# A change to a kernel

A Trainium2 kernel in raw Bass. Each change is traced through the code before it is run; then its result is given, and at the end why.

## The inputs

From the reference program:

~~~python
kernel_name = 'mk_xattn_ffn_d1_seqx_r8_f5f931'
~~~

The reference program's inputs, by name, type and shape:

~~~text
x: float32 [4, 512, 128]
ctx_1024: float32 [4, 77, 128]
L0_xattn_w_q: float32 [128, 128]
L0_xattn_b_q: float32 [128]
L0_xattn_w_kv: float32 [128, 256]
L0_xattn_b_kv: float32 [256]
L0_xattn_w_out: float32 [128, 128]
L0_xattn_b_out: float32 [128]
L0_ffn_gate_w: float32 [8, 128]
L0_ffn_gate_b: float32 [8]
L0_ffn_w1: float32 [8, 128, 176]
L0_ffn_b1: float32 [8, 176]
L0_ffn_w3: float32 [8, 128, 176]
L0_ffn_b3: float32 [8, 176]
L0_ffn_w2: float32 [8, 176, 128]
L0_ffn_b2: float32 [8, 128]
L0_ffn_sw1: float32 [128, 176]
L0_ffn_sb1: float32 [176]
L0_ffn_sw3: float32 [128, 176]
L0_ffn_sb3: float32 [176]
L0_ffn_sw2: float32 [176, 128]
L0_ffn_sb2: float32 [128]
~~~

## The kernel

This version passes the check below. Parts that the changes do not touch are left out, as marked.

~~~python
from contextlib import ExitStack
import concourse.bass as bass
from concourse import mybir
from concourse.alu_op_type import AluOpType as ALU
B, S, D, Z = 4, 512, 128, 77
HEADS, HD = 16, 8
E, HID = 8, 176
P = 128
NT = S // P
HZ = HEADS * Z
NZC = -(-HZ // P)
HZP = NZC * P
HALF = HZ // 2
QUART = HZ // 4
VC = HD + 1
VW_W = HEADS * VC
WIN_HEADS = 11
NFC = -(-(E + 1) * HID // P)
NEC = E * HID // P
FP = NFC * P
BANK = 512
# ... lines 22 to 37 stand in the diff
    st = ExitStack()
    with st:
        def sb(name, cols, dt=f32):
            return st.enter_context(nc.sbuf_tensor(name, [P, cols], dt))
        def bank(name, n=1):
            return st.enter_context(nc.psum_tensor(name, [P, n * BANK], f32))
        def sem(name):
            return st.enter_context(nc.semaphore(name))
# ... lines 46 to 59 stand in the diff
        w3_hi, w3_lo = sb("w3_hi", FP, f32r), sb("w3_lo", FP, f32r)
        w2_hi, w2_lo = sb("w2_hi", FP, f32r), sb("w2_lo", FP, f32r)
        b2_st = sb("b2_st", D, f32r)
        sel = sb("sel", NEC * P, f32r)
# ... lines 64 to 71 stand in the diff
        mhalf = sb("mhalf", B * NT)
        spare = sb("spare", 1)
        xn1, xn2 = sb("xn1", S), sb("xn2", S)
        xt = sb("xt", S)
        q_hi, q_lo = sb("q_hi", S, f32r), sb("q_lo", S, f32r)
# ... lines 77 to 84 left out
        x2t_hi, x2t_lo = sb("x2t_hi", S, f32r), sb("x2t_lo", S, f32r)
        gmax, gsum, grec = sb("gmax", NT), sb("gsum", NT), sb("grec", NT)
        ge, gs, gbias = sb("ge", NT * E), sb("gs", NT * E), sb("gbias", NT * E)
        cgt, ceq = sb("cgt", NT * E * E), sb("ceq", NT * E * E)
        rank, chosen = sb("rank", NT * E), sb("chosen", NT * E)
# ... lines 90 to 100 stand in the diff
        y_sb = sb("y_sb", S)
        ps_lg = bank("ps_lg", 2)
        ps_t = bank("ps_t")
        ps_m = bank("ps_m")
        ps_u, ps_v = bank("ps_u"), bank("ps_v")
        ps_rby = bank("ps_rby", 2)
        ps_rb = ps_rby[:, 0:BANK]
# ... lines 108 to 114 stand in the diff
        def turn_bank(f, g):
            return ps_t if f is not None else (ps_t, ps_u, ps_v)[g]
        def lg_banks(f, half):
            return ps_rby if f is None and half % 2 else ps_lg
        def group(g):
            return range(4 * g, min(4 * g + 4, NZC))
        def routed(n):
            return CHUNKS[n] < NEC
# ... lines 123 to 129 stand in the diff
            return sum(1 for i in chunks if i < n)
        x0_in, x_in = sem("x0_in"), sem("x_in")
        kv_in = sem("kv_in")
        attn_in, wo_in = sem("attn_in"), sem("wo_in")
        ffn_in = sem("ffn_in")
        out_done = sem("out_done")
        pads = sem("pads")
        k_proj, k_bias, k_split = sem("k_proj"), sem("k_bias"), sem("k_split")
        ones_ready, xb_ready = sem("ones_ready"), sem("xb_ready")
        w2_half, w_his, w_split = sem("w2_half"), sem("w_his"), sem("w_split")
        ln1_stats, ln1_mv, ln1_eps, ln1_rstd = (sem(n) for n in ("ln1_stats", "ln1_mv", "ln1_eps", "ln1_rstd"))
# ... lines 141 to 148 stand in the diff
        mx_ready, lg_sub = sem("mx_ready"), sem("lg_sub")
        pt_ps_ready, pt_moved = sem("pt_ps_ready"), sem("pt_moved")
        av_ready, rden_ready, ao_ready = sem("av_ready"), sem("rden_ready"), sem("ao_ready")
        aot_ps_ready, aot_ready, proj_ready, x1_ready = (sem(n) for n in ("aot_ps_ready", "aot_ready", "proj_ready", "x1_ready"))
        x2_ps_ready, x2_ready, x2_hi_ready, x2_lo_ready = (sem(n) for n in ("x2_ps_ready", "x2_ready", "x2_hi_ready", "x2_lo_ready"))
        gate_ready, gchain, gexp_ready, gsub_ready = sem("gate_ready"), sem("gchain"), sem("gexp_ready"), sem("gsub_ready")
        rw_ready, rwt_ps_ready, rwt_ready = (sem(n) for n in ("rw_ready", "rwt_ps_ready", "rwt_ready"))
        u_ready, u_moved = sem("u_ready"), sem("u_moved")
        v_ready, p_ready = sem("v_ready"), sem("p_ready")
        t_ready, rb_ready, pr_ready, h_ready = sem("t_ready"), sem("rb_ready"), sem("pr_ready"), sem("h_ready")
        h_hi_ready = sem("h_hi_ready")
# ... lines 160 to 166 stand in the diff
                both(a, a - 1)
            last(B - 1)
        def spread_keys(engine, kb, k, a):
            return engine.tensor_tensor(kb[:, :].rearrange("p (h z) -> p h z", h=HEADS),
                                        k[:, bass.ds(a * Z, Z)].bitcast(f32).unsqueeze(1).broadcast_to([P, HEADS, Z]),
# ... lines 172 to 174 left out
        def _(sp):
            sp.dma_start(x_all[:, 0:S], x[0, :, :]).then_inc(x0_in, 16)
            sp.dma_start(wkv_sb[:, :], w_kv).then_inc(kv_in, 16)
            sp.dma_start(ctx_sb[:, :], ctx_t).then_inc(kv_in, 16)
# ... lines 179 to 185 stand in the diff
            sp.dma_start(w1_sb[:, 0:(E + 1) * HID], w1).then_inc(ffn_in, 16)
            sp.dma_start(w3_sb[:, 0:(E + 1) * HID], w3).then_inc(ffn_in, 16)
            sp.dma_start(w2_sb[:, 0:FP - D], w2[:, 0:FP - D]).then_inc(ffn_in, 16)
            last = (E + 1) * HID - (NFC - 1) * P
            sp.wait_ge(pads, 5)
            sp.dma_start(w2_sb[0:last, FP - D:FP], w2[0:last, FP - D:FP]).then_inc(ffn_in, 16)
            sp.dma_start(gw_sb[:, 0:E], gate_wt).then_inc(ffn_in, 16)
            for q in range(3):
# ... lines 194 to 202 stand in the diff
            def store(b):
                sp.wait_ge(y_moved, b + 2)
                sp.dma_start(out[b, :, :], y_sb[:, :]).then_inc(out_done, 16)
            fetch(1)
            with sp.Fori(2, B) as b:
# ... lines 208 to 211 left out
            sp.wait_ge(out_done, 16 * (B + 1))
        @block.gpsimd
        def _(pool):
# ... lines 215 to 225 left out
                rstd_step(rstd2[:, :], veps2[:, :]).then_inc(ln2_rstd, 1)
            def keys(a):
# ... lines 228 to 241 stand in the diff
                pool.wait_ge(ln1_rstd, 2)
                pool.tensor_tensor(b2_st[third, :], b2_sb[third, :], b2_st[third, :].bitcast(f32), ALU.subtract).then_inc(w_split, 1)
                pool.wait_ge(w_split, 1)
                for i, (lo, w, hi) in enumerate(((w1_lo, w1_sb, w1_hi), (w3_lo, w3_sb, w3_hi), (w2_lo, w2_sb, w2_hi))):
                    pool.wait_ge(w_his, 2 + i)
                    pool.tensor_tensor(lo[:, :], w[:, :], hi[:, :].bitcast(f32), ALU.subtract).then_inc(w_split, 1)
            def multiply(f, n):
                pool.wait_ge(p_ready, f * NFC + n + 3)
                pool.wait_ge(rb_moved, f * len(AIDED) + before(AIDED, n) + 2)
                pool.wait_ge(h_ready, f * NFC + n - 1)
                pool.tensor_tensor(pr_sb[n % 2][:, :], rb_sb[:, :], p_sb[n % 2][:, :], ALU.mult).then_inc(pr_aided, 1)
            def lower(f, n):
                k = f * NFC + n
                pool.wait_ge(h_hi_ready, f * len(SPLIT) + before(SPLIT, n) + 1)
                pool.wait_ge(down_done, k + 1)
                pool.tensor_tensor(h_lo[n % 3][:, :], h_sb[h_slot(n)][:, :], h_hi[n % 3][:, :].bitcast(f32),
                                   ALU.subtract).then_inc(h_lo_ready, 1)
            def first():
                pool.wait_ge(ln1_eps, 1)
                rstd_step(rstd1[:, 0:NT], veps1[:, 0:NT]).then_inc(ln1_rstd, 1)
# ... lines 262 to 270 stand in the diff
                                   x_all[:, :].rearrange("p (t d) -> p t d", d=D),
                                   vec[:, V_BO:V_BO + D].unsqueeze(1).broadcast_to([P, B * NT, D]),
                                   ALU.add).then_inc(xb_ready, 1)
                pool.wait_ge(ln1_eps, 2)
                rstd_step(rstd1[:, NT:B * NT], veps1[:, NT:B * NT]).then_inc(ln1_rstd, 1)
                weights()
# ... lines 277 to 286 stand in the diff
                rstd2_step(a)
                multiply(f, 10)
# ... lines 289 to 298 stand in the diff
            for s, credit in ((pt_moved, 1), (u_moved, 1), (y_moved, 1), (out_done, 16)):
                act.sem_inc(s, credit)
            act.wait_ge(k_proj, 1)
            act.activation(k_f[:, :], ps_t[:, 0:B * Z], ACT.Identity, bias=bk).then_inc(k_bias, 1)
            def weights(i):
                if i == 0:
                    act.wait_ge(ffn_in, 16 * N_FFN_IN)
                    act.wait_ge(pads, N_PADS)
                    act.activation(w2_sb[:, NEC * P:FP], w2_sb[:, NEC * P:FP], ACT.Copy, scale=0.5).then_inc(w2_half, 1)
                    act.activation(b2_st[:, :], b2_sb[:, :], ACT.Copy).then_inc(w_his, 1)
# ... lines 309 to 311 left out
                act.activation(hi[:, :], w[:, :], ACT.Copy).then_inc(w_his, 1)
            def normalise_2(a, tiles):
                act.wait_ge(ln2_shift, a)
                for t in tiles:
                    act.activation(tile_of(xn2, t), tile_of(x1, t), ACT.Identity,
                                   bias=nmr2[:, t:t + 1], scale=rstd2[:, t:t + 1]).then_inc(xn2_ready, 1)
            def move_xt(a):
                act.wait_ge(xt_ps_ready, a + 1)
                act.activation(xt[:, :], ps_t[:, :], ACT.Copy).then_inc(xt_ready, 1)
# ... lines 321 to 331 stand in the diff
                act.wait_ge(lg_sub, a * 2 * NT + half + 2)
                act.activation(part, part, ACT.Exp).then_inc(exp_done, 1)
            def move_pt(a, t, g, f):
                cols = min(BANK, HZP - g * BANK)
# ... lines 336 to 338 left out
                act.activation(pt[t % 2][:, g * BANK:g * BANK + cols], turn_bank(f, g)[:, 0:cols], ACT.Copy).then_inc(pt_moved, 1)
            def move_aot(a):
                act.wait_ge(aot_ps_ready, a + 1)
                act.activation(aot[:, :], ps_t[:, :], ACT.Identity, bias=bv).then_inc(aot_ready, 1)
            def move_x2(a):
                act.wait_ge(x2_ps_ready, a + 1)
                act.activation(x2t[:, :], ps_t[:, :], ACT.Copy).then_inc(x2_ready, 1)
            def x2_upper(f):
                act.wait_ge(x2_ps_ready, f + 1)
                act.wait_ge(v_ready, f * NFC + 1)
                act.activation(x2t_hi[:, :], ps_t[:, :], ACT.Copy).then_inc(x2_hi_ready, 1)
# ... lines 350 to 352 left out
            def move_rwt(f):
                act.wait_ge(rwt_ps_ready, f + 1)
                act.activation(rwt[:, :], ps_t[:, :], ACT.Copy).then_inc(rwt_ready, 1)
            def u_step(f, n):
                k, c = f * NFC + n, CHUNKS[n]
                act.wait_ge(u_ready, k + 1)
                act.wait_ge(p_ready, k + 1)
                act.activation(u_sb[n % 2][:, :], ps_u[:, :], ACT.Identity, bias=vec[:, V_B1 + c:V_B1 + c + 1]) \
                    .then_inc(u_moved, 1)
            def move_rb(f, n):
                if n not in AIDED:
                    return
                e = f * NEC + n - NSH
                act.wait_ge(rb_ready, e + 1)
                act.wait_ge(pr_aided, f * len(AIDED) + before(AIDED, n) + 1)
                act.activation(rb_sb[:, :], ps_rb[:, :], ACT.Copy).then_inc(rb_moved, 1)
            def tanh_step(f, n):
                act.wait_ge(p_ready, f * NFC + n + 3)
                act.activation(t_sb[n % 2][:, :], p_sb[n % 2][:, :], ACT.Tanh, scale=0.5).then_inc(t_ready, 1)
            def upper(f, n):
                if n not in SPLIT:
                    return
                k = f * NFC + n
                act.wait_ge(h_ready, k + 1)
                act.wait_ge(down_done, k + 1)
                act.activation(h_hi[n % 3][:, :], h_sb[h_slot(n)][:, :], ACT.Copy).then_inc(h_hi_ready, 1)
            def move_y(f):
                act.wait_ge(down_done, f * NFC + NFC + 3)
# ... lines 381 to 392 stand in the diff
                for t in range(NT):
                    for g in range(3):
# ... lines 395 to 404 left out
                tanh_step(0, 0)
            def both(a, f):
# ... lines 407 to 424 stand in the diff
                    move_pt(a, t, 0, f)
                    move_pt(a, t, 1, f)
                    upper(f, n - 1)
# ... lines 428 to 450 left out
                tanh_step(a, 0)
                move_y(f)
            def last(f):
                for n in range(1, NFC):
                    u_step(f, n)
                    upper(f, n - 1)
                    if n > 3:
                        move_rb(f, n - 1)
                    tanh_step(f, n)
                    if n == 3:
                        move_rwt(f)
                        move_rb(f, 2)
                move_y(f)
# ... lines 464 to 470 stand in the diff
                    dve.bn_stats(stats1[:, 6 * t:6 * t + 6], tile_of(x_all, t)).then_inc(ln1_stats, 1)
            def ln1(tiles):
# ... lines 473 to 479 left out
            def normalise1(part, tiles):
# ... lines 481 to 483 left out
                for t in tiles:
                    dve.tensor_scalar(tile_of(xn1 if part == 0 else x_all, t), tile_of(x_all, t), mv1[:, 2 * t:2 * t + 1],
                                      rstd1[:, t:t + 1], ALU.subtract, ALU.mult).then_inc(ln1_done, 1)
            def q_lower(a):
                dve.wait_ge(q_hi_ready, a + 1)
                dve.scalar_tensor_tensor(q_lo[:, :], ps_m[:, :], bq, q_hi[:, :].bitcast(f32),
                                         ALU.add, ALU.subtract).then_inc(q_lo_ready, 1)
            def logits(a, half, f):
                t, g = divmod(half, 2)
                k = a * 2 * NT + half
                dst = lg[t % 2][:, g * HALF:(g + 1) * HALF].rearrange("p (a h z) -> p a h z", a=2, z=Z)
                m = mx[:, g * 8:g * 8 + 8].rearrange("p (a h) -> p a h", a=2)
                src = lg_banks(f, half)[:, :].rearrange("p (a n) -> p a n", a=2)[:, :, 0:QUART].rearrange("p a (h z) -> p a h z", z=Z)
# ... lines 497 to 499 left out
                if t == 0:
                    dve.tensor_tensor(dst, src, cst[:, C_TRI:C_TRI + Z].unsqueeze(1).unsqueeze(1).broadcast_to([P, 2, 4, Z]),
                                      ALU.subtract).then_inc(lg_masked, 1)
                    src = dst
                    dve.wait_ge(lg_masked, 2 * a + g + 1)
                dve.tensor_reduce(m, src, AX, ALU.max).then_inc(mx_ready, 1)
                dve.wait_ge(mx_ready, k + 2)
                dve.tensor_tensor(dst, src, m.unsqueeze(3).broadcast_to([P, 2, 4, Z]), ALU.subtract).then_inc(lg_sub, 1)
            def normalise(a, pr):
                src = ps_m[:, 0:2 * VW_W].rearrange("p (t h v) -> p t h v", t=2, v=VC)
                rd = rden[:, :].rearrange("p (t h) -> p t h", t=2)
                dve.wait_ge(av_ready, a * NT + 2 * pr + 2)
                dve.reciprocal(rd, src[:, :, :, HD]).then_inc(rden_ready, 1)
                dve.wait_ge(rden_ready, 2 * a + pr + 1)
                dve.tensor_tensor(ao[:, 2 * pr * P:2 * (pr + 1) * P].rearrange("p (t h v) -> p t h v", t=2, v=HD),
                                  src[:, :, :, 0:HD], rd.unsqueeze(3).broadcast_to([P, 2, HEADS, HD]),
                                  ALU.mult).then_inc(ao_ready, 1)
            def residual(a):
                dve.wait_ge(proj_ready, a + 1)
                dve.wait_ge(xb_ready, 1)
                dve.tensor_tensor(x1[:, :], ps_m[:, :], xb_all[:, bass.ds(a * S, S)], ALU.add).then_inc(x1_ready, 1)
            def stats2_step(a):
                dve.wait_ge(x1_ready, a + 1)
                for t in range(NT):
                    dve.bn_stats(stats2[:, 6 * t:6 * t + 6], tile_of(x1, t)).then_inc(ln2_stats, 1)
# ... lines 525 to 557 left out
            def router_softmax(f):
                dve.wait_ge(gexp_ready, f + 1)
                link(f, 2, dve.tensor_reduce(gsum[:, :], tok(ge), AX, ALU.add))
                link(f, 3, dve.reciprocal(grec[:, :], gsum[:, :]))
                link(f, 4, dve.tensor_tensor(tok(gs), tok(ge), per_token(grec), ALU.mult))
                link(f, 5, dve.tensor_tensor(tok(gbias), tok(gs),
                                             vec[:, V_GB:V_GB + E].unsqueeze(1).broadcast_to([P, NT, E]), ALU.add))
            def router_compare(f):
                mine = tok(gbias).unsqueeze(3).broadcast_to([P, NT, E, E])
                others = tok(gbias).unsqueeze(2).broadcast_to([P, NT, E, E])
                dve.tensor_tensor(cgt[:, :].rearrange("p (t e f) -> p t e f", e=E, f=E), others, mine, ALU.is_gt)
                last = dve.tensor_tensor(ceq[:, :].rearrange("p (t e f) -> p t e f", e=E, f=E), others, mine, ALU.is_equal)
                last.then_inc(gchain, 1)
            def router_choose(f):
                dve.wait_ge(gchain, f * LINKS + 6)
                eqt = ceq[:, :].rearrange("p (t n) -> p t n", t=NT)
                link(f, 7, dve.tensor_tensor(eqt, eqt, cst[:, C_LT:C_LT + E * E].unsqueeze(1).broadcast_to([P, NT, E * E]), ALU.mult))
                link(f, 8, dve.tensor_tensor(cgt[:, :], cgt[:, :], ceq[:, :], ALU.add))
                link(f, 9, dve.tensor_reduce(rank[:, :], cgt[:, :].rearrange("p (n f) -> p n f", f=E), AX, ALU.add))
                link(f, 10, dve.tensor_scalar(chosen[:, :], rank[:, :], 2.0, None, ALU.is_lt))
                link(f, 11, dve.tensor_tensor(tok(gs), tok(gs), tok(chosen), ALU.mult))
                link(f, 12, dve.tensor_copy(rw_hi[:, :], gs[:, :]))
                hi = tok(rw_hi).bitcast(f32)
                dve.tensor_copy(rw3[:, :, 0:E], hi)
                dve.tensor_copy(rw3[:, :, 64:64 + E], hi)
                dve.tensor_tensor(rw3[:, :, 32:32 + E], tok(gs), hi, ALU.subtract).then_inc(rw_ready, 1)
            def p_step(f, n):
# ... lines 585 to 591 left out
                dve.scalar_tensor_tensor(p_sb[n % 2][:, :], ps_v[:, :], vec[:, V_B3 + c:V_B3 + c + 1],
                                         u_sb[n % 2][:, :], ALU.add, ALU.mult).then_inc(p_ready, 1)
            def multiply(f, n):
                if n in ALONE:
                    k, e = f * NFC + n, f * NEC + n - NSH
                    dve.wait_ge(h_ready, k - 1)
                    dve.wait_ge(p_ready, k + 3)
                    dve.wait_ge(rb_ready, e + 1)
                    dve.tensor_tensor(pr_sb[n % 2][:, :], ps_rb[:, :], p_sb[n % 2][:, :], ALU.mult).then_inc(pr_ready, 1)
            def gate(f, n):
                k, src = f * NFC + n, p_sb[n % 2]
                if n in ALONE:
                    dve.wait_ge(pr_ready, f * len(ALONE) + before(ALONE, n) + 2)
                if n in AIDED:
                    dve.wait_ge(pr_aided, f * len(AIDED) + before(AIDED, n) + 2)
                if routed(n):
                    src = pr_sb[n % 2]
                dve.wait_ge(t_ready, k + 1)
                dve.wait_ge(down_done, k + 1)
# ... lines 611 to 616 stand in the diff
                normalise1(0, range(0, NT))
# ... lines 618 to 620 left out
                dve.tensor_tensor(k_lo[:, :], k_f[:, :], k_hi[:, :].bitcast(f32), ALU.subtract).then_inc(k_split, 1)
# ... lines 622 to 633 stand in the diff
                        logits(0, 2 * t + 4, None)
# ... lines 635 to 653 left out
            def both(a, f):
# ... lines 655 to 694 left out
                multiply(f, 12)
                gate(f, 12)
                router_scores(a)
                p_step(a, 0)
            def last(f):
                gate(f, 0)
                p_step(f, 1)
                router_softmax(f)
                p_step(f, 2)
                router_compare(f)
                gate(f, 1)
                router_choose(f)
                p_step(f, 3)
                gate(f, 2)
                for n in range(4, NFC):
                    if n - 1 in ALONE:
                        multiply(f, n - 1)
                        gate(f, n - 1)
                    p_step(f, n)
                    if n - 1 in AIDED:
# ... lines 715 to 719 left out
        def _(pe):
            pe.sem_inc(v_ready, 1)
            def three(dst, hi, lo, mhi, mlo, start=True, stop=True):
                pe.matmul(dst, hi, mhi, start=start, stop=False)
                pe.matmul(dst, hi, mlo, start=False, stop=False)
                return pe.matmul(dst, lo, mhi, start=False, stop=stop)
            def transposes(src):
                for t in range(NT):
                    last = pe.transpose(tile_of(ps_t, t), tile_of(src, t), ident)
# ... lines 729 to 734 stand in the diff
                    pe.wait_ge(attn_in, 16 * N_ATTN_IN)
                    pe.wait_ge(ln1_done, NT)
                else:
                    pe.wait_ge(xn1_in, 16 * a)
                transposes(xn1).then_inc(xt_ps_ready, 1)
            def queries(a, f):
                pe.wait_ge(xt_ready, a + 1)
# ... lines 742 to 764 stand in the diff
                if half == 0:
                    if f is None:
                        pe.wait_ge(kb_ready, 1)
                        pe.wait_ge(kb_lo_ready, 1)
                    else:
                        pe.wait_ge(kb_ready, 2 * a + 1)
                    pe.wait_ge(q_hi_ready, a + 1)
                    pe.wait_ge(q_lo_ready, a + 1)
                if f is not None:
                    pe.wait_ge(lg_sub, k + 1)
                elif half >= 2:
                    pe.wait_ge(lg_sub, k)
                for i in range(2):
                    cols = slice(g * HALF + i * QUART, g * HALF + (i + 1) * QUART)
                    last = three(lg_banks(f, half)[:, i * BANK:i * BANK + QUART], tile_of(q_hi, t), tile_of(q_lo, t), kb_hi[:, cols], kb_lo[:, cols])
                last.then_inc(lg_ready, 1)
            def turn_probs(a, t, g, f):
                k = a * 3 * NT + 3 * t + g
# ... lines 783 to 789 stand in the diff
                    pe.wait_ge(pt_moved, k - 1)
# ... lines 791 to 800 stand in the diff
                o = (t % 2) * VW_W
                for c in range(NZC):
# ... lines 803 to 809 stand in the diff
                transposes(ao).then_inc(aot_ps_ready, 1)
            def project(a):
                pe.wait_ge(aot_ready, a + 1)
                pe.wait_ge(wo_in, 16)
                for t in range(NT):
                    last = pe.matmul(tile_of(ps_m, t), tile_of(aot, t), wo_sb[:, :], start=True, stop=True)
                last.then_inc(proj_ready, 1)
# ... lines 817 to 819 left out
            def router(a):
                pe.wait_ge(x2_ready, a + 1)
                pe.wait_ge(ffn_in, 16 * N_FFN_IN)
                for t in range(NT):
                    last = pe.matmul(ps_m[:, t * GW:(t + 1) * GW], tile_of(x2t, t), gw_sb[:, :], start=True, stop=True)
                last.then_inc(gate_ready, 1)
            def up_u(f, n):
                k, c = f * NFC + n, CHUNKS[n]
                pe.wait_ge(u_moved, k + 1)
                three(ps_u[:, :], tile_of(w1_hi, c), tile_of(w1_lo, c), x2t_hi[:, :], x2t_lo[:, :]).then_inc(u_ready, 1)
            def up_v(f, n):
                k, c = f * NFC + n, CHUNKS[n]
                pe.wait_ge(p_ready, k + 2)
                three(ps_v[:, :], tile_of(w3_hi, c), tile_of(w3_lo, c), x2t_hi[:, :], x2t_lo[:, :]).then_inc(v_ready, 1)
            def spread(f, n):
                if n == NSH:
                    pe.wait_ge(rwt_ready, f + 1)
                if n - 1 in AIDED:
                    pe.wait_ge(rb_moved, f * len(AIDED) + before(AIDED, n - 1) + 2)
                else:
                    pe.wait_ge(pr_ready, f * len(ALONE) + before(ALONE, n) + 1)
                pe.matmul(ps_rb[:, :], tile_of(sel, CHUNKS[n]), rwt[:, :], start=True, stop=True).then_inc(rb_ready, 1)
            def down(f, n, start=False, stop=False):
# ... lines 843 to 845 left out
                if n in SPLIT:
                    pe.wait_ge(h_lo_ready, f * len(SPLIT) + before(SPLIT, n) + 1)
                else:
                    pe.wait_ge(h_ready, f * NFC + n + 1)
                    return pe.matmul(ps_y[:, :], tile_of(w2_sb, c), h_sb[h_slot(n)][:, :], start=start, stop=stop).then_inc(down_done, 1)
                return three(ps_y[:, :], tile_of(w2_hi, c), tile_of(w2_lo, c), h_hi[n % 3][:, :], h_lo[n % 3][:, :],
                             start=start, stop=stop).then_inc(down_done, 1)
            def bias_and_residual(f):
                pe.wait_ge(rwt_ready, f + 1)
                pe.matmul(ps_y[:, :], b2_st[:, :], rwt[:, :], start=False, stop=False)
                for t in range(NT):
                    pe.matmul(tile_of(ps_y, t), tile_of(x1, t), ident, start=False, stop=False)
# ... lines 858 to 872 stand in the diff
                    for g in range(3):
                        turn_probs(0, t, g, None)
# ... lines 875 to 881 stand in the diff
                start_up(0)
# ... lines 883 to 889 left out
            def both(a, f):
                turn_x(a)
# ... lines 892 to 901 stand in the diff
                up_v(f, 3)
                down(f, 0, start=True)
# ... lines 904 to 910 stand in the diff
                down(f, 1)
                turn_probs(a, 0, 0, f)
                logits(a, 2, f)
                turn_probs(a, 0, 1, f)
# ... lines 915 to 921 stand in the diff
                    spread(f, n - 1)
# ... lines 923 to 925 left out
                    down(f, n - 2)
# ... lines 927 to 933 stand in the diff
                up_v(f, 7)
                turn_probs(a, NT - 1, 1, f)
# ... lines 936 to 942 stand in the diff
                    spread(f, n - 1)
# ... lines 944 to 957 left out
            def last(f):
                for n in range(1, NFC):
                    up_u(f, n)
                    if n >= 4:
                        spread(f, n - 1)
                    if n >= 5:
                        down(f, n - 3)
                    up_v(f, n)
                    if n == 2:
                        down(f, 0, start=True)
                    if n == 3:
                        down(f, 1)
                        turn_rw(None, f)
                        bias_and_residual(f)
                        spread(f, 2)
                spread(f, 12)
                down(f, 10)
                down(f, 11)
                down(f, 12, stop=True)
            pipeline(pe, first, both, last)
def kernel(**inputs):
    import numpy as np
# ... lines 980 to 982 left out
    f = np.float32
    def rows(v, n):
        flat = np.concatenate([v.reshape(-1), np.zeros(n * P - v.size, f)])
        return flat.reshape(n, P).T
# ... lines 987 to 993 stand in the diff
    w2 = w2.reshape(NFC, P, D).transpose(1, 0, 2).reshape(P, FP)
    b1 = np.concatenate([a["L0_ffn_b1"].reshape(-1), a["L0_ffn_sb1"]])
    b3 = np.concatenate([a["L0_ffn_b3"].reshape(-1), a["L0_ffn_sb3"]])
    vecs = np.concatenate([
        a["L0_xattn_b_q"][:, None], a["L0_xattn_b_kv"][:D, None], a["L0_xattn_b_kv"][D:, None], rows(b1, NFC), rows(b3, NFC),
        np.broadcast_to(a["L0_xattn_b_out"], (P, D)), np.broadcast_to(a["L0_ffn_gate_b"], (P, E)),
    ], axis=1)
    zrow = np.arange(HZP).reshape(NZC, P).T // Z
    consts = np.concatenate([
        np.eye(P, dtype=f),
        (np.arange(P)[:, None] // HD == np.arange(HEADS)).astype(f),
        np.where(np.arange(Z)[None, :] >= np.arange(P)[:, None], f(MASK), f(0)),
        (zrow[:, :, None] == np.arange(HEADS)).astype(f).reshape(P, NZC * HEADS),
        np.broadcast_to(np.tril(np.ones((E, E), f), -1).reshape(-1), (P, E * E)),
# ... lines 1008 to 1014 stand in the diff
    }
    arrays = {k: np.ascontiguousarray(v) for k, v in arrays.items()}
# ... lines 1017 to 1022 left out
~~~

## The check

Each version is built for the chip and then run in the instruction-level simulator with its race detector on. The run must end, and the outputs must be finite and agree with the reference within bounds. A version can fail by a data race, a semaphore race, a deadlock, NaN or inf, wrong values, a read of memory that it has not written, or a refusal by the build. The simulator fills memory that was never written with NaN and refuses most reads of bytes that still belong to an earlier tile. The race detector takes semaphore waits and drains, with what follows from them, as order. Queue order serves between TensorE's matmuls and transposes, except in the row-tile case below; on another engine it does not order a compute instruction's write after an earlier compute instruction's read, whatever the distance. It also counts as data races, when nothing orders them, two engines on one PSUM bank and 32-partition quadrant, reads included; two matmuls from different row tiles of one tiling mode into one bank and quadrant; and two Pool instructions in which different Q7 cores both read or both write the same 16 partitions, the cores being counted from each operand's start partition. A wait on an engine's compute instruction covers its earlier compute instructions. Most reads of SBUF or PSUM bytes last written under another tensor's name are refused, padding included.

## Change 1, to the kernel above

~~~diff
--- before.py
+++ after.py
@@ -22,16 +22,17 @@
 EPS = 1e-5
 MASK = 1e12
 GW = 96
-REP = 3 * Z
 CHUNKS = list(range(NEC, NFC)) + list(range(NEC))
 assert NEC * P == E * HID
+PIECES = [(c, h, max(c * P, h * Z), min((c + 1) * P, (h + 1) * Z)) for h in range(HEADS)
+          for c in range(h * Z // P, ((h + 1) * Z - 1) // P + 1)]
 C_ID, C_HM, C_TRI, C_ZM, C_LT = 0, P, P + HEADS, P + HEADS + Z, P + HEADS + Z + NZC * HEADS
 C_END = C_LT + E * E
 V_BQ, V_BK, V_BV, V_B1, V_B3 = 0, 1, 2, 3, 3 + NFC
 V_BO = V_B3 + NFC
 V_GB = V_BO + D
 V_END = V_GB + E
-def build(nc, x, ctx_t, ctx_rep, w_q, w_kv, w_out, gate_wt, w1, w3, w2, b2, vecs, consts, sel_rows, out):
+def build(nc, x, ctx_t, w_q, w_kv, w_out, gate_wt, w1, w3, w2, b2, vecs, consts, sel_rows, out):
     f32, f32r = mybir.dt.float32, mybir.dt.float32r
     ACT = mybir.ActivationFunctionType
     AX = mybir.AxisListType.X
@@ -46,14 +47,13 @@
         x_all = sb("x_all", B * S)
         xb_all = sb("xb_all", B * S)
         ctx_sb = sb("ctx_sb", B * Z)
-        rep_cur = sb("rep_cur", REP)
         wq_sb = sb("wq_sb", D)
         wkv_sb = sb("wkv_sb", 2 * D)
         wo_sb = sb("wo_sb", D)
         gw_sb = sb("gw_sb", GW)
         cst = sb("cst", C_END)
         vec = sb("vec", V_END)
-        w1_sb, w3_sb, w2_sb = sb("w1_sb", FP), sb("w3_sb", FP), sb("w2_sb", FP)
+        w2_sb = sb("w2_sb", FP)
         b2_sb = sb("b2_sb", D)
         sel_sb = sb("sel_sb", NEC * P)
         w1_hi, w1_lo = sb("w1_hi", FP, f32r), sb("w1_lo", FP, f32r)
@@ -64,8 +64,8 @@
         k_f = sb("k_f", B * Z)
         k_hi, k_lo = sb("k_hi", B * Z, f32r), sb("k_lo", B * Z, f32r)
         kb_hi, kb_lo = sb("kb_hi", HZ, f32r), sb("kb_lo", HZ, f32r)
-        v_sb = sb("v_sb", HZP)
-        vw = sb("vw", NZC * VW_W)
+        v_sb = sb("v_sb", B * D)
+        vw = sb("vw", B * NZC * VW_W)
         stats1, mv1, veps1, rstd1 = sb("stats1", B * NT * 6), sb("mv1", B * NT * 2), sb("veps1", B * NT), sb("rstd1", B * NT)
         stats2, mv2, veps2, rstd2 = sb("stats2", NT * 6), sb("mv2", NT * 2), sb("veps2", NT), sb("rstd2", NT)
         nmr2 = sb("nmr2", NT)
@@ -90,11 +90,11 @@
         rw_hi = sb("rw_hi", NT * E, f32r)
         rw = sb("rw", NT * P)
         rwt = sb("rwt", S, f32r)
-        u_sb = [sb(f"u_sb{i}", S) for i in range(2)]
-        p_sb = [sb(f"p_sb{i}", S) for i in range(2)]
-        t_sb = [sb(f"t_sb{i}", S) for i in range(2)]
+        up_work, tr_work = sb("up_work", 4 * S), sb("tr_work", 4 * S)
+        u_sb, p_sb = ([up_work[:, (i + j) * S:(i + j + 1) * S] for j in range(2)] for i in (0, 2))
+        t_sb, pr_sb = ([tr_work[:, (i + j) * S:(i + j + 1) * S] for j in range(2)] for i in (0, 2))
+        w1_sb, w3_sb = up_work[:, 0:FP], tr_work[:, 0:FP]
         rb_sb = sb("rb_sb", S)
-        pr_sb = [sb(f"pr_sb{i}", S) for i in range(2)]
         h_sb = [sb(f"h_sb{i}", S) for i in range(4)]
         h_hi = [sb(f"h_hi{i}", S, f32r) for i in range(3)]
         h_lo = [sb(f"h_lo{i}", S, f32r) for i in range(3)]
@@ -108,7 +108,7 @@
         ps_y = ps_rby[:, BANK:2 * BANK]
         ident = cst[:, C_ID:C_ID + P]
         bq, bk, bv = (vec[:, v:v + 1] for v in (V_BQ, V_BK, V_BV))
-        vw4 = vw[:, :].rearrange("p (c h v) -> p c h v", c=NZC, h=HEADS)
+        vw4 = vw[:, :].rearrange("p (b c n) -> p b c n", b=B, c=NZC)
         rw3 = rw[:, :].rearrange("p (t n) -> p t n", t=NT)
         def tile_of(ap, t):
             return ap[:, t * P:(t + 1) * P]
@@ -123,7 +123,7 @@
         NSH = NFC - NEC
         def h_slot(n):
             return n % 3 if n else 3
-        SPLIT = list(range(3, 8))
+        SPLIT = list(range(8))
         AIDED = [2, 8, 9, 10, 11]
         ALONE = [n for n in range(NFC) if routed(n) and n not in AIDED]
         def before(chunks, n):
@@ -141,8 +141,9 @@
         ln2_stats, ln2_mv, ln2_eps, ln2_rstd = (sem(n) for n in ("ln2_stats", "ln2_mv", "ln2_eps", "ln2_rstd"))
         ln1_done, ln2_shift = sem("ln1_done"), sem("ln2_shift")
         xn2_ready = sem("xn2_ready")
-        kb_ready, kb_lo_ready, rep_in, xn1_in = sem("kb_ready"), sem("kb_lo_ready"), sem("rep_in"), sem("xn1_in")
-        vp_ready, v_moved, vw_ready = sem("vp_ready"), sem("v_moved"), sem("vw_ready")
+        kb_ready, kb_lo_ready, xn1_in = sem("kb_ready"), sem("kb_lo_ready"), sem("xn1_in")
+        vp_ready, v_moved, vw_zero, vw_zero_rest = (sem(n) for n in ("vp_ready", "v_moved", "vw_zero", "vw_zero_rest"))
+        vw_in, vw_rest_in = sem("vw_in"), sem("vw_rest_in")
         xt_ps_ready, xt_ready = sem("xt_ps_ready"), sem("xt_ready")
         q_ps_ready, q_hi_ready, q_lo_ready = sem("q_ps_ready"), sem("q_hi_ready"), sem("q_lo_ready")
         lg_ready, lg_masked, exp_done = sem("lg_ready"), sem("lg_masked"), sem("exp_done")
@@ -160,7 +161,7 @@
         h_lo_ready, rb_moved, pr_aided = sem("h_lo_ready"), sem("rb_moved"), sem("pr_aided")
         down_done = sem("down_done")
         y_moved = sem("y_moved")
-        N_KV_IN, N_ATTN_IN, N_FFN_IN, N_PADS = 3, 3, 10, 12
+        N_KV_IN, N_ATTN_IN, N_FFN_IN, N_PADS = 3, 2, 10, 12
         def pipeline(engine, first, both, last):
             first()
             with engine.Fori(1, B) as a:
@@ -179,7 +180,6 @@
             sp.dma_start(vec[:, :], vecs).then_inc(kv_in, 16)
             sp.dma_start(cst[:, :], consts).then_inc(attn_in, 16)
             sp.dma_start(wq_sb[:, :], w_q).then_inc(attn_in, 16)
-            sp.dma_start(rep_cur[:, :], ctx_rep[:, 0:REP]).then_inc(attn_in, 16)
             sp.dma_start(x_all[:, S:B * S].rearrange("p (b n) -> p b n", b=B - 1),
                          x[1:B, :, :].rearrange("b p n -> p b n")).then_inc(x_in, 16)
             sp.dma_start(wo_sb[:, :], w_out).then_inc(wo_in, 16)
@@ -194,9 +194,18 @@
                 sp.dma_start(b2_sb[32 * q:32 * q + E + 1, :], b2).then_inc(ffn_in, 16)
             for q in range(2):
                 sp.dma_start(sel_sb[32 * q:32 * q + E, :], sel_rows).then_inc(ffn_in, 16)
+            def place_values(batches, done):
+                n = len(batches)
+                src = v_sb[:, batches[0] * D:(batches[-1] + 1) * D].rearrange("p (b n) -> p b n", b=n)
+                for c, h, r0, r1 in PIECES:
+                    sp.dma_start(vw4[r0 - c * P:r1 - c * P, batches[0]:batches[-1] + 1, c, h * VC:h * VC + HD],
+                                 src[r0 - h * Z:r1 - h * Z, :, h * HD:(h + 1) * HD]).then_inc(done, 16)
+            sp.wait_ge(v_moved, 1)
+            sp.wait_ge(vw_zero, 1)
+            place_values(range(1), vw_in)
+            sp.wait_ge(vw_zero_rest, 1)
+            place_values(range(1, B), vw_rest_in)
             def fetch(b):
-                sp.wait_ge(vp_ready, 3 * b)
-                sp.dma_start(rep_cur[:, :], ctx_rep[:, bass.ds(b * REP, REP)]).then_inc(rep_in, 16)
                 sp.wait_ge(ln1_done, b * NT + NT)
                 sp.wait_ge(xt_ps_ready, b)
                 sp.dma_start(xn1[:, :], x_all[:, bass.ds(b * S, S)]).then_inc(xn1_in, 16)
@@ -228,14 +237,6 @@
                 pool.wait_ge(mx_ready, 2 * NT * a + 1)
                 spread_keys(pool, kb_hi, k_hi, a).then_inc(kb_ready, 1)
                 spread_keys(pool, kb_lo, k_lo, a).then_inc(kb_ready, 1)
-            def values(a, g):
-                c0, n = group(g)[0], len(group(g))
-                pool.wait_ge(v_moved, 3 * a + g + 1)
-                pool.tensor_tensor(vw4[:, c0:c0 + n, :, 0:HD],
-                                   v_sb[:, c0 * P:(c0 + n) * P].rearrange("p (c h v) -> p c h v", c=n, v=HD),
-                                   cst[:, C_ZM + c0 * HEADS:C_ZM + (c0 + n) * HEADS]
-                                   .rearrange("p (c h) -> p c h", c=n).unsqueeze(3).broadcast_to([P, n, HEADS, HD]),
-                                   ALU.mult).then_inc(vw_ready, 1)
             def weights():
                 third = slice(64, 96)
                 pool.wait_ge(w_his, 1)
@@ -262,9 +263,7 @@
                 pool.wait_ge(attn_in, 16 * N_ATTN_IN)
                 pool.wait_ge(k_split, 1)
                 spread_keys(pool, kb_hi, k_hi, 0).then_inc(kb_ready, 1)
-                pool.wait_ge(ones_ready, 1)
-                for g in range(3):
-                    values(0, g)
+                pool.memset(vw[:, NZC * VW_W:B * NZC * VW_W], 0.0).then_inc(vw_zero_rest, 1)
                 pool.wait_ge(x_in, 16)
                 pool.wait_ge(x0_in, 16)
                 pool.tensor_tensor(xb_all[:, :].rearrange("p (t d) -> p t d", d=D),
@@ -277,10 +276,10 @@
                 rstd2_step(0)
             def both(a, f):
                 keys(a)
-                for g in range(3):
-                    values(a, g)
+                lower(f, 0)
+                lower(f, 1)
                 multiply(f, 2)
-                for n in SPLIT:
+                for n in range(2, 8):
                     lower(f, n)
                 multiply(f, 8)
                 multiply(f, 9)
@@ -289,10 +288,10 @@
                 multiply(f, 11)
             def last(f):
                 for n in range(NFC):
+                    if n in AIDED:
+                        multiply(f, n)
                     if n in SPLIT:
                         lower(f, n)
-                    if n in AIDED:
-                        multiply(f, n)
             pipeline(pool, first, both, last)
         @block.scalar
         def _(act):
@@ -321,11 +320,9 @@
             def q_upper(a):
                 act.wait_ge(q_ps_ready, a + 1)
                 act.activation(q_hi[:, :], ps_m[:, :], ACT.Identity, bias=bq).then_inc(q_hi_ready, 1)
-            def move_values(a, g):
-                n = len(group(g)) * P
-                act.wait_ge(vp_ready, 3 * a + g + 1)
-                act.wait_ge(vw_ready, 3 * a + 1)
-                act.activation(v_sb[:, g * BANK:g * BANK + n], (ps_m if g == 1 else ps_t)[:, 0:n], ACT.Copy).then_inc(v_moved, 1)
+            def move_values():
+                act.wait_ge(vp_ready, 1)
+                act.activation(v_sb[0:Z, :], ps_v[0:Z, :], ACT.Copy).then_inc(v_moved, 1)
             def exps(a, half):
                 t, g = divmod(half, 2)
                 part = lg[t % 2][:, g * HALF:(g + 1) * HALF]
@@ -381,12 +378,10 @@
                 act.wait_ge(out_done, 16 * f + 16)
                 act.activation(y_sb[:, :], ps_y[:, :], ACT.Copy).then_inc(y_moved, 1)
             def first():
+                move_values()
                 move_xt(0)
                 q_upper(0)
-                move_values(0, 0)
-                move_values(0, 1)
                 exps(0, 0)
-                move_values(0, 2)
                 exps(0, 1)
                 exps(0, 2)
                 exps(0, 3)
@@ -407,18 +402,18 @@
                 move_xt(a)
                 u_step(f, 1)
                 q_upper(a)
-                move_values(a, 0)
+                upper(f, 0)
                 tanh_step(f, 1)
                 u_step(f, 2)
-                move_values(a, 1)
+                upper(f, 1)
                 tanh_step(f, 2)
                 u_step(f, 3)
                 move_rwt(f)
                 exps(a, 0)
-                move_values(a, 2)
                 move_rb(f, 2)
                 tanh_step(f, 3)
                 exps(a, 1)
+                upper(f, 2)
                 for t in range(NT):
                     n = 4 + t
                     u_step(f, n)
@@ -464,7 +459,7 @@
             pipeline(act, first, both, last)
         @block.vector
         def _(dve):
-            for s, credit in ((lg_sub, 1), (mx_ready, 1), (vw_ready, 1), (p_ready, 2), (pr_ready, 1), (down_done, 3), (rb_moved, 1), (pr_aided, 1)):
+            for s, credit in ((lg_sub, 1), (mx_ready, 1), (p_ready, 2), (pr_ready, 1), (down_done, 3), (rb_moved, 1), (pr_aided, 1)):
                 dve.sem_inc(s, credit)
             def stats1_step(tiles):
                 for t in tiles:
@@ -611,6 +606,7 @@
                 dve.scalar_tensor_tensor(h_sb[h_slot(n)][:, :], t_sb[n % 2][:, :], 1.0, src[:, :],
                                          ALU.add, ALU.mult).then_inc(h_ready, 1)
             def first():
+                dve.memset(vw[:, 0:NZC * VW_W], 0.0).then_inc(vw_zero, 1)
                 dve.wait_ge(x0_in, 16)
                 stats1_step(range(0, NT))
                 ln1(range(0, NT))
@@ -622,12 +618,14 @@
                 dve.wait_ge(attn_in, 16 * N_ATTN_IN)
                 dve.wait_ge(k_split, 2)
                 spread_keys(dve, kb_lo, k_lo, 0).then_inc(kb_lo_ready, 1)
-                dve.tensor_copy(vw4[:, :, :, HD], cst[:, C_ZM:C_ZM + NZC * HEADS].rearrange("p (c h) -> p c h", c=NZC)) \
-                    .then_inc(ones_ready, 1)
                 q_lower(0)
                 logits(0, 0, None)
                 logits(0, 1, None)
                 logits(0, 2, None)
+                dve.wait_ge(vw_zero_rest, 1)
+                dve.wait_ge(vw_zero, 1)
+                dve.tensor_copy(vw[:, :].rearrange("p (b n v) -> p b n v", b=B, v=VC)[:, :, :, HD],
+                                cst[:, C_ZM:C_ZM + NZC * HEADS].unsqueeze(1).broadcast_to([P, B, NZC * HEADS])).then_inc(ones_ready, 1)
                 logits(0, 3, None)
                 for t in range(NT):
                     if t < NT - 2:
@@ -729,6 +727,9 @@
                 return last
             pe.wait_ge(kv_in, 16 * N_KV_IN)
             pe.matmul(ps_t[:, 0:B * Z], wkv_sb[:, 0:D], ctx_sb[:, :], start=True, stop=True).then_inc(k_proj, 1)
+            for b in range(B):
+                last = pe.matmul(ps_v[0:Z, b * D:(b + 1) * D], ctx_sb[:, b * Z:(b + 1) * Z], wkv_sb[:, D:2 * D], start=True, stop=True)
+            last.then_inc(vp_ready, 1)
             pe.wait_ge(k_bias, 1)
             def turn_x(a):
                 if type(a) is int:
@@ -742,23 +743,6 @@
                 if f is not None:
                     pe.wait_ge(gsub_ready, f + 1)
                 pe.matmul(ps_m[:, :], wq_sb[:, :], xt[:, :], start=True, stop=True).then_inc(q_ps_ready, 1)
-            def values(a, g, f):
-                if g == 0:
-                    if type(a) is not int:
-                        pe.wait_ge(rep_in, 16 * a)
-                    pe.wait_ge(xt_ready, a + 1)
-                elif g == 1:
-                    pe.wait_ge(q_hi_ready, a + 1)
-                    pe.wait_ge(q_lo_ready, a + 1)
-                elif f is not None:
-                    pe.wait_ge(rwt_ready, f + 1)
-                else:
-                    pe.wait_ge(v_moved, 3 * a + 1)
-                dst = ps_m if g == 1 else ps_t
-                for c in group(g):
-                    o = c * P % Z
-                    last = pe.matmul(tile_of(dst, c - 4 * g), rep_cur[:, o:o + P], wkv_sb[:, D:2 * D], start=True, stop=True)
-                last.then_inc(vp_ready, 1)
             def logits(a, half, f):
                 t, g = divmod(half, 2)
                 k = a * 2 * NT + half
@@ -783,7 +767,10 @@
                 if g == 0:
                     pe.wait_ge(exp_done, a * 2 * NT + 2 * t + 2)
                     if t == 0:
-                        pe.wait_ge(v_moved, 3 * a + 3)
+                        if f is None:
+                            pe.wait_ge(xt_ready, 1)
+                        else:
+                            pe.wait_ge(rwt_ready, f + 1)
                 if f is not None:
                     pe.wait_ge(pt_moved, k + 1)
                 elif t > 0:
@@ -791,10 +778,13 @@
                 for c in group(g):
                     last = pe.transpose(tile_of(turn_bank(f, g), c - 4 * g), tile_of(lg[t % 2], c), ident)
                 last.then_inc(pt_ps_ready, 1)
-            def weigh(a, t):
+            def weigh(a, t, f):
                 pe.wait_ge(pt_moved, a * 3 * NT + 3 * t + 4)
                 if t == 0:
-                    pe.wait_ge(vw_ready, 3 * a + 4)
+                    if f is None:
+                        pe.wait_ge(vw_in, 16 * len(PIECES))
+                    else:
+                        pe.wait_ge(vw_rest_in, 16 * len(PIECES))
                     pe.wait_ge(ones_ready, 1)
                 if t == 2:
                     pe.wait_ge(ao_ready, 2 * a + 1)
@@ -803,7 +793,7 @@
                     w0 = 0 if c == 0 else min(c * P // Z, HEADS - WIN_HEADS) * VC
                     w1_ = VW_W if c == 0 else w0 + WIN_HEADS * VC
                     last = pe.matmul(ps_m[:, o + w0:o + w1_], tile_of(pt[t % 2], c),
-                                     vw[:, c * VW_W + w0:c * VW_W + w1_], start=(c == 0), stop=(c == NZC - 1))
+                                     vw[:, bass.ds((a * NZC + c) * VW_W + w0, w1_ - w0)], start=(c == 0), stop=(c == NZC - 1))
                 last.then_inc(av_ready, 1)
             def turn_ao(a):
                 pe.wait_ge(ao_ready, 2 * a + 2)
@@ -858,15 +848,13 @@
             def turn_rw(a, f):
                 pe.wait_ge(rw_ready, f + 1)
                 if a is not None:
-                    pe.wait_ge(v_moved, 3 * a + 1)
+                    pe.wait_ge(xt_ready, a + 1)
                 transposes(rw).then_inc(rwt_ps_ready, 1)
             def first():
                 turn_x(0)
                 queries(0, None)
                 logits(0, 0, None)
                 logits(0, 1, None)
-                for g in range(3):
-                    values(0, g, None)
                 logits(0, 2, None)
                 logits(0, 3, None)
                 for t in range(NT):
@@ -875,7 +863,7 @@
                     if t < NT - 2:
                         logits(0, 2 * t + 4, None)
                         logits(0, 2 * t + 5, None)
-                    weigh(0, t)
+                    weigh(0, t, None)
                 turn_ao(0)
                 project(0)
                 turn_x2(0)
@@ -892,10 +880,8 @@
                 up_u(f, 1)
                 up_v(f, 1)
                 queries(a, f)
-                values(a, 0, f)
                 up_u(f, 2)
                 up_v(f, 2)
-                values(a, 1, f)
                 logits(a, 0, f)
                 up_u(f, 3)
                 turn_rw(a, f)
@@ -904,7 +890,6 @@
                 logits(a, 1, f)
                 spread(f, 2)
                 bias_and_residual(f)
-                values(a, 2, f)
                 up_u(f, 4)
                 spread(f, 3)
                 up_v(f, 4)
@@ -915,7 +900,7 @@
                 down(f, 2)
                 turn_probs(a, 0, 2, f)
                 logits(a, 3, f)
-                weigh(a, 0)
+                weigh(a, 0, f)
                 for t in range(1, NT - 1):
                     n = 4 + t
                     up_u(f, n)
@@ -927,7 +912,7 @@
                     up_v(f, n)
                     turn_probs(a, t, 2, f)
                     logits(a, 2 * t + 3, f)
-                    weigh(a, t)
+                    weigh(a, t, f)
                 up_u(f, 7)
                 spread(f, 6)
                 turn_probs(a, NT - 1, 0, f)
@@ -936,7 +921,7 @@
                 down(f, 5)
                 turn_probs(a, NT - 1, 2, f)
                 up_u(f, 8)
-                weigh(a, NT - 1)
+                weigh(a, NT - 1, f)
                 for n in range(8, NFC):
                     if n > 8:
                         up_u(f, n)
@@ -987,7 +972,6 @@
     x = a["x"].reshape(B, NT, P, D).transpose(0, 2, 1, 3).reshape(B, P, NT * D)
     ctx = a["ctx_1024"].transpose(2, 0, 1)
     ctx_t = ctx.reshape(D, B * Z)
-    ctx_rep = np.concatenate([ctx, ctx, ctx], axis=2).reshape(D, B * REP)
     def up(w, sw):
         return np.concatenate([w.transpose(1, 0, 2).reshape(D, E * HID), sw], axis=1)
     w2 = np.concatenate([a["L0_ffn_w2"].reshape(E * HID, D), a["L0_ffn_sw2"], np.zeros((FP - (E + 1) * HID, D), f)])
@@ -1008,7 +992,7 @@
     ], axis=1)
     sel_rows = np.where(np.arange(NEC * P)[None, :] // HID == np.arange(E)[:, None], f(0.5), f(0))
     arrays = {
-        "x": x, "ctx_t": ctx_t, "ctx_rep": ctx_rep, "w_q": a["L0_xattn_w_q"], "w_kv": a["L0_xattn_w_kv"],
+        "x": x, "ctx_t": ctx_t, "w_q": a["L0_xattn_w_q"], "w_kv": a["L0_xattn_w_kv"],
         "w_out": a["L0_xattn_w_out"], "gate_wt": a["L0_ffn_gate_w"].T,
         "w1": up(a["L0_ffn_w1"], a["L0_ffn_sw1"]), "w3": up(a["L0_ffn_w3"], a["L0_ffn_sw3"]), "w2": w2,
         "b2": np.concatenate([a["L0_ffn_b2"], a["L0_ffn_sb2"][None]]), "vecs": vecs, "consts": consts, "sel_rows": sel_rows,
~~~

### Trace

1. The diff, in order:
   - Constants: REP goes and PIECES comes in. `build` loses ctx_rep.
   - SBUF: rep_cur goes. w1_sb and w3_sb become views of up_work and tr_work, which also hold u, p, t and pr. v_sb is B*D wide and vw holds four batches.
   - vw4 gets a batch axis.
   - SPLIT goes from 3..7 to 0..7.
   - Semaphores: rep_in and vw_ready go; vw_zero, vw_zero_rest, vw_in and vw_rest_in come in. N_ATTN_IN becomes 2.
   - SP: `place_values` DMAs are added, and fetch loses its rep part.
   - Pool: values go, a vw memset is added, and the lower/multiply order changes in both and last.
   - Act: one move_values reads ps_v; upper 0, 1 and 2 are placed in both.
   - DVE: a vw memset is added, and the ones copy covers all batches.
   - PE: four value matmuls go to ps_v, values go, and waits and vw offsets change.
   - Host: ctx_rep goes.

2. Value projection. `ps_v[0:Z, b*D:(b+1)*D]` takes ctx_sb columns b*77.. as stationary and wkv_sb[:, D:2*D] as moving, giving [77, 128] for each of 4 batches: 512 columns, one bank. Each group is a single matmul, so a later `start=True` clears bits and not data (the Trainium skill, PSUM page). Operands come under `kv_in` 48. Act reads after `vp_ready` 1. Does turn_probs(0,0,2,None), which writes ps_v, follow that read? PE waits exp_done 2 before g=0, and the exps come after move_values on Act. Closed.

3. Placement. HZ = 1232 has 16 heads and 9 chunk boundaries (128..1152), none a multiple of 77, so there are 25 pieces. Head 1: rows 77..128 go to chunk 0, partitions 77..127, from v_sb rows 0..50; rows 128..154 go to chunk 1, partitions 0..25, from rows 51..76. Both sides are [rows, n, 8]. Batch 0 waits v_moved 1 and vw_zero 1; the rest waits vw_zero_rest 1. PE waits for 400, the full total, on each semaphore, so no partial count is used. Pad rows 80..127 of chunk 9 keep the memset zero.

4. Ones column. The view is [P, 4, 160] against cst [P, 160] broadcast. DVE waits for both memsets, and cst is in under attn_in 32 (cst and wq, two DMAs, matching N_ATTN_IN = 2). Does the copy collide with the placement DMAs? They take columns h*9..h*9+7 while the copy takes h*9+8, so the bytes differ. PE waits `ones_ready`. Batch offset (a*10+c)*144+w0: a=3, c=9, w0=45 ends at 39*144+45+99 = 5760, exactly the width.

5. Aliased weights. FP = 13*128 = 1664 fits in 2048 columns. First write of u_sb[0]: `act.wait_ge(u_ready, k + 1)`, and the three matmuls before it use w1_lo, which Pool computes from w1_sb after w_his. p_sb follows the v matmuls, which use w3_lo; t and pr follow p. PE's wait on w_split is in left-out lines, but those operands needed it before as well, and the aliased reads lie behind the same results. SBUF shrinks overall through rep_cur and the separate weight buffers, against vw's growth of 4320 columns; the full total cannot be formed from the print.

6. Removed value groups. ps_t: turn_rw now waits xt_ready a+1, and turn_probs(a,0,0,f) waits rwt_ready f+1, so both Act reads are finished. ps_m: weigh(a,0) follows logits(a,0), which waited for q_hi_ready and q_lo_ready. xn1 fetch still waits for ln1_done and xt_ps_ready. No wait was lost there.

7. SPLIT buffers. h_hi[0] for n=0 of round f was last used by n=6 of round f-1. `down_done >= 13f+1` with credit 3 means 13f-2 downs, through n=10 of that round. n=3 after n=0: down_done 13f+4 gives 13f+1 downs, so down 0 is done. Counts use len(SPLIT) = 8 everywhere.

8. Does the wider SPLIT close a cycle in both? Act runs upper(f,0) after q_upper and upper(f,1) after u_step 2. upper(f,2) comes after `move_rb(f, 2)`, tanh 3 and exps(a,1). Pool runs lower 0, lower 1, multiply 2, then lower 2. Chunk 2's product needs move_rb(f,2), which stands ahead of upper(f,2). The DVE body here is left out; the printed Act and Pool orders show no cycle of their own.

9. The same question for last, f = 3, where all four streams are printed enough. Act's loop is untouched: `u_step(f, n)`, `upper(f, n - 1)`, then tanh_step, and only after that `if n == 3: move_rwt(f)` and `move_rb(f, 2)`.
   - n=1: upper(3,0) waits h_ready 40. DVE's gate(3,0) comes first in its last. Passes.
   - n=2: upper(3,1) waits h_ready 41. gate(3,1) follows p_step 2, whose u_moved came from u_step(3,2) just before. tanh 1 is already issued. Passes.
   - n=3: upper(3,2). Formerly 2 was outside SPLIT and the call returned. Now it waits `h_ready >= 39+2+1 = 42`, which is gate(3,2).

10. Who supplies 42? gate(3,2): 2 is in AIDED, so DVE waits `pr_aided >= 3*5+0+2 = 17`. The credit 1 plus 15 from rounds 0..2 gives 16, so Pool's multiply(3,2) is required. That waits `rb_moved >= 15+0+2 = 17`; again credit plus 15 gives 16, so Act's move_rb(3,2) is required. It sits behind upper(3,2) in Act's own stream. move_rwt(3) is behind it too, so PE's spread(3,2) cannot get rwt_ready 4 either. No credit for h_ready appears among the printed credits, and gate gives one per chunk.

11. Can Pool's new order rescue it? Pool's last now runs multiply(3,2) before lower(3,2), which removes a Pool-side cycle only. Pool stops at rb_moved 17, DVE at pr_aided 17, Act at h_ready 42, and PE at rwt_ready 4 in bias_and_residual. The ring is closed on every schedule.

12. Weighing: the placement DMAs, aliasing and bank reuse all close on their waits. The one certain fault is in the last round, where Act waits for chunk 2's gate before moving the broadcast that the gate needs. The forecast is a hang once the loops are done.

Verdict before the run: it deadlocks (chance of passing: 3 in 100).

### Result

The version deadlocked.

~~~text
DeadlockException: Deadlock detected!
simulate(): machine quiescent with 23 timeline(s) still parked — deadlock:
  Core 0: PL waits for ACT, ACT waits for DVE, DVE waits for PL.
  The program has branches, so an instruction said to be still to come may never run.
  Core 0: PL is stuck at I-338 (EventSemaphore, just before kernel.py:253): rb_moved (Sem176) is 16 and must be >= 17. ACT I-784 (Activation, kernel.py:365) would add 1, but comes 5 instructions after I-776, where ACT is stuck; 4 more instructions would add to it.
  Core 0: ACT is stuck at I-776 (EventSemaphore, just before kernel.py:375): h_ready (Sem173) is 41 and must be >= 42. DVE I-1472 (TensorScalarPtr, kernel.py:606) would add 1, but comes 1 instruction after I-1471, where DVE is stuck; 10 more instructions would add to it.
  Core 0: DVE is stuck at I-1471 (EventSemaphore, just before kernel.py:606): pr_aided (Sem177) is 16 and must be >= 17. PL I-339 (TensorTensor, kernel.py:253) would add 1, but comes 1 instruction after I-338, where PL is stuck; 4 more instructions would add to 
~~~

## Trying a fix

Steps 9 and 10 found this ring: ACT I-776 has h_ready 41 of 42, DVE I-1471 pr_aided 16 of 17, PL I-338 rb_moved 16 of 17. The cut message changes nothing. Act's last must issue move_rwt and move_rb(f, 2) before upper(f, 2), as its both does.

~~~diff
--- before.py
+++ after.py
@@ -449,11 +449,11 @@
                 for n in range(1, NFC):
                     u_step(f, n)
+                    if n == 3:
+                        move_rwt(f)
+                        move_rb(f, 2)
                     upper(f, n - 1)
                     if n > 3:
                         move_rb(f, n - 1)
                     tanh_step(f, n)
-                    if n == 3:
-                        move_rwt(f)
-                        move_rb(f, 2)
                 move_y(f)
             pipeline(act, first, both, last)
~~~

PE reaches turn_rw after down(3,1), whose split halves precede Act's n == 3, and p_step(3,3) needs only u_step(3,3), already issued. Then rb_moved reaches 17, Pool's product gives pr_aided 17, gate(3,2) gives h_ready 42, and upper(3,2) passes. No count or buffer changes, and tanh 3 still follows its p_ready wait. Chunk 2 is the only one in both SPLIT and AIDED. The remaining risk is a race or wrong value hidden behind the hang. Chance of passing: 88 in 100.

The patched version passed the check.

The run confirms the reorder: the loops end, no race shows, and the outputs agree with the reference; it was not run on a chip. It cures the ring and keeps the whole change, but tanh 3 now also follows `move_rwt(f)` and `move_rb(f, 2)`. The forecast's "needs only u_step(3,3)" is false: p_step also reads `ps_v`, so up_v(3,3) must be done; the waits of `p_step` stand in left-out lines. Nor do both "split halves" precede Act's n == 3: `lower` is Pool's.

## Why change 1 failed

An engine does not reach its later increments while a wait is unmet: Act stood at `upper(3,2)`, whose `h_ready` depends, through DVE and Pool, on the `move_rb(3,2)` behind it. This rests on code and message. Before the change, `SPLIT = list(range(3, 8))` made `upper` return at once for chunk 2, and `both` keeps `move_rb(f, 2)` ahead of it. A chip would hang too: the Trainium skill's page on debugging hangs lists an unsatisfiable set of semaphore waits as a cause.

The trace in hindsight. The forecast was right, and for the real cause. Steps 9 and 10 decided it, and step 11's ring is the reported one.

Step 5 is false in "SBUF shrinks overall through rep_cur and the separate weight buffers": those free 231 + 3328 = 3559 columns against vw's 4320. Only with v_sb's 768 does the net fall, by 7 columns.

Step 5 also rested on a left-out `w_split` wait, and step 8 on a left-out DVE body. The failing run reached the last round, and the patched version passed with neither part altered, so both doubts are settled for this check, as are the output values.

To carry over. When a change widens a list that turns a skipped call into a waiting one, check in every loop body, the last round's included, whether an increment that the wait depends on, directly or through other engines, is issued later by the same engine; look first at members shared with another list.
